# A change to a kernel

A Trainium2 kernel in raw Bass. Each change is traced through the code before it is run; then its result is given, and at the end why.

## The inputs

From the reference program:

~~~python
kernel_name = 'mk_xattn_ffn_d1_seqx_r8_d2ed59'
~~~

The reference program's inputs, by name, type and shape:

~~~text
x: float32 [8, 128, 256]
ctx_2048: float32 [8, 128, 256]
L0_xattn_Wq: float32 [256, 256]
L0_xattn_Wk: float32 [64, 256]
L0_xattn_Wv: float32 [64, 256]
L0_xattn_Wfc: float32 [256, 256]
L0_xattn_bfc: float32 [256]
L0_ffn_Wr: float32 [64, 256]
L0_ffn_router_bias: float32 [64]
L0_ffn_affinity: float32 [64, 4]
L0_ffn_te_W1: float32 [128, 256]
L0_ffn_te_b1: float32 [128]
L0_ffn_te_W2: float32 [4, 128]
L0_ffn_te_b2: float32 [4]
L0_ffn_Wg: float32 [64, 256, 64]
L0_ffn_Wu: float32 [64, 256, 64]
L0_ffn_Wd: float32 [64, 64, 256]
L0_ffn_Sg: float32 [2, 256, 256]
L0_ffn_Su: float32 [2, 256, 256]
L0_ffn_Sd: float32 [2, 256, 256]
~~~

## The kernel

This version passes the check below. Parts that the changes do not touch are left out, as marked.

~~~python
from contextlib import ExitStack
import concourse.bass as bass
from concourse import mybir
F32 = mybir.dt.float32
F32R = mybir.dt.float32r
I32 = mybir.dt.int32
ACT = mybir.ActivationFunctionType
ALU = mybir.AluOpType
AX_X = mybir.AxisListType.X
P = 128
B, T, D = 8, 128, 256
NC = D // P
# ... lines 13 to 18 left out
E, F = 64, 64
TOPK = 4
# ... lines 21 to 25 left out
SHARED_UNITS = N_SHARED * H_SHARED // P
SHARED_STEPS = 2 * SHARED_UNITS
EARLY = 3
EPS = 1e-5
SCALE = float(HD) ** -0.5
GUARD = 1e-8
FAR = 3.0e38
GROUP = 64
STATIC = E // 2
DYNAMIC = 32
GRPS = STATIC + DYNAMIC
# ... lines 37 to 43 stand in the diff
CHOICE = ("logits with bias", "eight largest", "four largest struck out", "chosen")
PLACES = ("groups", "whole groups", "room", "room added", "ends", "new places", "kept", "moved", "started", "places so far",
          "fits", "apart", "apart where it fits", "in new groups", "slots", "slots of the chosen", "slots by token",
          "rows of the slots")
GATE = ("domain logits", "their maximum", "domain logits less their maximum",
        "one over the domains' sum", "half the domain shares", "logits without the domains' share", "shares by domain",
# ... lines 50 to 60 stand in the diff
          ident_d, out):
    x_slots = nc.dram_tensor("x_slots", (SLOTS, D), F32, kind="Internal").ap()
    y_slots = nc.dram_tensor("y_slots", (SLOTS, D), F32, kind="Internal").ap()
    with ExitStack() as stack:
        def sb(name, shape, dt=F32):
            return stack.enter_context(nc.sbuf_tensor(name, shape, dt))
        def sem(name):
            return stack.enter_context(nc.semaphore(name))
        bank = [stack.enter_context(nc.psum_tensor(f"bank{i}", [P, 512], F32)) for i in range(8)]
# ... lines 70 to 73 left out
        R_ps, N_ps, M_ps = [MA[:, 0:HW], MB[:, 0:HW]], [MA[:, HW:], MB[:, HW:]], MB
        XT_ps, GU_ps, HT_ps, Y_ps = [MA, MB], bank[0:2], bank[2:4], bank[4:6]
# ... lines 76 to 83 left out
        wlo_at = nc.sbuf_base
# ... lines 85 to 88 left out
        w_at = nc.sbuf_base
        w_all = sb("w_all", [P, E * BLOCK])
        def carve(name, begin):
            at = [begin]
            def take(n, dt=F32):
                piece = nc.alloc_sbuf_tensor_at(f"{name}_{at[0]}", [P, n], dt, offset=at[0])
                at[0] += 4 * n
                return piece[:]
            return take
        of_low = carve("before_wlo", wlo_at + 4 * 2 * 3 * D)
        wq_n = of_low(NC * D).rearrange("p (c d) -> p c d", c=NC)
        wfc_n = of_low(NC * D).rearrange("p (c d) -> p c d", c=NC)
        wkv_n = of_low(D)
        w1_n = of_low(D)
        of_w = carve("before_w", w_at + 4 * FIRST_EXPERTS * BLOCK)
        wqT = sb("wqT", [P, NC * D])
        wfcT = sb("wfcT", [P, NC * D])
        wkvT = sb("wkvT", [P, NC * P])
        wrT = sb("wrT", [P, NC * E])
        wrT_hl = sb("wrT_hl", [P, NC, 2, E], F32R)
        w1T = sb("w1T", [P, NC * P])
        w2T = sb("w2T", [P, ND])
# ... lines 111 to 115 left out
        x_all = sb("x_all", [P, B * D])
        ctx_all = of_w(B * D)
# ... lines 118 to 128 left out
        xn = of_w(D)
        xcT = of_w(2 * D)
        qrep = [of_w(HEADS * STRIP, F32R) for i in range(2)]
        krep = of_w(GROUPS * STRIP, F32R)
        qT = [of_w(NG * J * T, F32R) for i in range(2)]
        kT = [of_w(NG * SG * T, F32R) for i in range(2)]
        HALF_STRIP = STRIP // NG
        Vw = [of_w(NG * (HALF_STRIP + SG * STRIP)).rearrange("p (G s) -> p G s", G=NG) for i in range(2)]
        v_sb = sb("v_sb", [P, GROUPS * HD])
        mx = [sb(f"mx{i}", [P, HEADS]) for i in range(2)]
        Pr_all = of_w(GROUPS * J * T)
        Pr = [Pr_all[:, g * J * T:(g + 1) * J * T] for g in range(GROUPS)]
        O_sb = of_w(J * T)
        rec = sb("rec", [P, HEADS])
# ... lines 143 to 149 stand in the diff
        td = sb("td", [B, ND])
        tdm = sb("tdm", [B, 1])
        tds = sb("tds", [B, 1])
        tdr = sb("tdr", [B, 1])
# ... lines 154 to 159 left out
        sil_at = nc.sbuf_base
        sil = [sb(f"sil{i}", [P, HALF]) for i in range(2)]
        of_sil = carve("before_sil", sil_at)
        zrow = of_sil(HALF)[:, 0:D]
        wr_n = of_sil(D)[0:E, :]
        w2_n = of_sil(P)[0:ND, :]
        aff_n = of_sil(ND)[0:E, :]
# ... lines 167 to 170 left out
        ex = of_raw(B * E)
        inc = of_raw(B * E)
        sm = of_raw(B * E)
# ... lines 174 to 177 left out
        top = sb("top", [P, B, TOPK + 8])
# ... lines 179 to 185 left out
        sm8 = sb("sm8", [P, B, 8])
        idx = sb("idx", [P, B * TOPK], I32)
        lmax = sb("lmax", [P, B])
        z_all = sb("z_all", [P, B])
        z_top = sb("z_top", [P, B])
        wk = sb("wk", [P, B * TOPK])
        before = sb("before", [P, 1])
# ... lines 193 to 198 stand in the diff
        tri = sb("tri", [P, P], F32R)
        ones = sb("ones", [P, P], F32R)
        of_hi = carve("after_whi", whi_at)
        of_lo = carve("after_wlo", wlo_at)
# ... lines 203 to 215 stand in the diff
        ctx_first, ctx_rest = sem("ctx_first"), sem("ctx_rest")
        raw_in = [sem(f"raw_in{i}") for i in range(2)]
# ... lines 218 to 223 stand in the diff
        pe_T1, pe_PJ, pe_QKT, pe_S, pe_qm0, pe_qm1, pe_ST, pe_PV, pe_OT, pe_AT, pe_FC, pe_XT = (
            sem(f"pe_{n}") for n in ("T1", "PJ", "QKT", "S", "qm0", "qm1", "ST", "PV", "OT", "AT", "FC", "XT"))
        pe_lg, pe_h1, pe_td, pe_tdT, pe_dom, pe_rank, pe_map = (
            sem(f"pe_{n}") for n in ("lg", "h1", "td", "tdT", "dom", "rank", "map"))
        pe_G, pe_U, pe_D = (sem(f"pe_{n}") for n in ("G", "U", "D"))
        pe_x, pe_gu, pe_hT, pe_y = (sem(f"pe_{n}") for n in ("x", "gu", "hT", "y"))
        a_w, a_xcT, a_qkv, a_V, a_kT, a_qT, a_qm, a_exp, a_O, a_attnT, a_x2hi = (
            sem(f"a_{n}") for n in ("w", "xcT", "qkv", "V", "kT", "qT", "qm", "exp", "O", "attnT", "x2hi"))
        a_h1, a_td, a_ex, a_sil, a_hhi, a_whi = (sem(f"a_{n}") for n in ("h1", "td", "ex", "sil", "hhi", "whi"))
        a_xs, a_sil2, a_hT, a_copy = (sem(f"a_{n}") for n in ("xs", "sil2", "hT", "copy"))
        (v_w, v_stats, v_xn, v_lo, v_qT, v_max, v_mhi, v_ml, v_qm, v_rec, v_norm, v_x2, v_x2n, v_x2lo, v_ident, v_zero) = (
            sem(f"v_{n}") for n in ("w", "stats", "xn", "lo", "qT", "max", "mhi", "ml", "qm", "rec", "norm",
                                    "x2", "x2n", "x2lo", "ident", "zero"))
        v_gate, v_su, v_h, v_hlo, v_z = (sem(f"v_{n}") for n in ("gate", "su", "h", "hlo", "z"))
# ... lines 238 to 243 stand in the diff
                return 0 <= k < B
            for n in range(FIRST_N, LAST_N + 1):
                body(n, n % 2, has)
        SPLIT_AT = {-1: (0, 1), 0: (2,), 1: (3,)}
# ... lines 248 to 253 stand in the diff
            if isinstance(value, int) and value <= 0:
                return
            eng.wait_ge(s, value)
        block = stack.enter_context(nc.Block())
        @block.sync
        def _(sp):
            sp.dma_start(x_all[:, 0:D], x[0]).then_inc(x_first, 16)
            sp.dma_start(ident[:], ident_d).then_inc(arrived["ident"], 16)
            sp.dma_start(wq_n[:], Wq.rearrange("(a p) i -> p a i", p=P)).then_inc(arrived["wq"], 16)
            sp.dma_start(ctx_all[:, 0:D], ctx[0]).then_inc(ctx_first, 16)
            sp.dma_start(wkv_n[0:64, :], Wk).then_inc(arrived["wkv"], 16)
            sp.dma_start(wkv_n[64:128, :], Wv).then_inc(arrived["wkv"], 16)
            sp.dma_start(x_all[:, D:].rearrange("p (b d) -> p b d", b=B - 1),
                         x[1:B].rearrange("b p d -> p b d")).then_inc(x_rest, 16)
            sp.dma_start(ctx_all[:, D:].rearrange("p (b d) -> p b d", b=B - 1),
                         ctx[1:B].rearrange("b p d -> p b d")).then_inc(ctx_rest, 16)
            sp.dma_start(wfc_n[:], Wfc.rearrange("(a p) i -> p a i", p=P)).then_inc(arrived["wfc"], 16)
            sp.dma_start(wr_n[:], Wr).then_inc(arrived["wr"], 16)
            sp.dma_start(w1_n[:], W1).then_inc(arrived["w1"], 16)
            sp.dma_start(w2_n[:], W2).then_inc(arrived["w2"], 16)
            sp.dma_start(aff_n[:], aff).then_inc(arrived["aff"], 16)
            sp.dma_start(bfc_b[:], bfc.rearrange("(a n) -> a n", a=1).broadcast_to([P, D])).then_inc(arrived["bfc"], 16)
            sp.dma_start(b1_c[:], b1.rearrange("(p a) -> p a", a=1)).then_inc(arrived["b1"], 16)
            sp.dma_start(b2_b[:], b2.rearrange("(a n) -> a n", a=1).broadcast_to([B, ND])).then_inc(arrived["b2"], 16)
            sp.dma_start(rbias_b[:], rbias.rearrange("(a n) -> a n", a=1).broadcast_to([P, E])).then_inc(arrived["rbias"], 16)
            def load_unit(i, gate_up, down):
                for m in range(2):
                    dst = raw[i][:, m * D:(m + 1) * D]
                    sp.dma_start(dst.rearrange("p (c f) -> p c f", c=NC), gate_up[m]).then_inc(raw_in[i], 16)
                sp.dma_start(raw[i][:, 2 * D:3 * D], down).then_inc(raw_in[i], 16)
            def shared(u):
                s, h = divmod(u, H_SHARED // P)
                cols = slice(h * P, (h + 1) * P)
                return ([w[s, :, cols].rearrange("(p c) f -> p c f", c=NC) for w in (Sg, Su)],
# ... lines 288 to 302 stand in the diff
            sp.wait_ge(g_zero, 1)
            for q in range(8):
                sp.wait_ge(pe_FC, q // 2 + 1)
                n_ = SLOTS // 8
                sp.dma_start(x_slots[q * n_:(q + 1) * n_].rearrange("(g p) d -> p g d", p=P),
                             zrow[:].rearrange("p (a d) -> p a d", a=1).broadcast_to([P, n_ // P, D])).then_inc(zero_in, 16)
            for k in range(FIRST_EXPERTS // 8):
                sp.wait_ge(pe_FC, 5 + k)
                load_experts(k)
            sp.wait_ge(v_x2, B)
            for k in range(FIRST_EXPERTS // 8, E // 8):
                load_experts(k)
            def load_slots(g):
                i = g % x_tiles
                wait(sp, pe_x, g - x_tiles + 1)
                sp.dma_start(xt[i][:], x_slots[g * P:(g + 1) * P, :]).then_inc(xt_in[i], 16)
            def store_slots(g):
                sp.wait_ge(v_y, g + 1)
                sp.dma_start(y_slots[g * P:(g + 1) * P, :], ysb[g % 3]).then_inc(y_stored[g % 3], 16)
# ... lines 322 to 339 stand in the diff
        def _(pool):
            for tile, value in ((moment_of[:, :, 0], 0.5), (moment_of[:, :, 1], 1.0 / D), (moment_of[:, :, 2], 0.25),
                                (eps[:], EPS), (minus_half[:], -0.5), (zeros[:], 0.0)):
                last = nc.gpsimd.memset(tile, value)
            last.then_inc(g_const, 1)
            add, sub, mul = ALU.add, ALU.subtract, ALU.mult
            def deviations(lo, hi, before):
                r = slice(lo, hi)
                done = [before]
                def step(out_, a, b, op):
                    nc.gpsimd.tensor_tensor(out_, a, b, op).then_inc(g_ln, 1)
                    done[0] = done[0] + 1
                    pool.wait_ge(g_ln, done[0])
                step(terms[:, r, 0:2], stats[:, r, 0, 1:3], stats[:, r, 1, 1:3], add)
# ... lines 354 to 364 left out
            def keep_rows(k):
                nc.gpsimd.tensor_copy(x_all[:, bass.ds(k * D, D)], x2n[:]).then_inc(g_x2, 1)
            def body(n, odd, has):
                if n_is(n, FIRST_N):
# ... lines 369 to 387 left out
                    nc.gpsimd.memset(cap[:, 0:E], float(GROUP)).then_inc(g_const, 1)
                    pool.wait_ge(v_stats, 2)
                    deviations(1, B, LN_STEPS)
                if has(n - 2):
                    k = n - 2
                    pool.wait_ge(v_stats, k + 3)
                    wait(pool, v_x2n, k)
                    deviations(LN2, LN2 + 1, LN_STEPS * (k + 2))
                if has(n) and (not isinstance(n, int) or has(n + 2)):
                    pool.wait_ge(pe_qm1, n + 1)
                    m = minus_maxima(odd, 0, 2)
                    nc.gpsimd.tensor_tensor(m, zeros[:], zeros[:], ALU.add).then_inc(g_clear, 1)
# ... lines 400 to 402 left out
                if n_is(n, 0):
                    pool.wait_ge(x_rest, 16)
                    pool.wait_ge(arrived["bfc"], 16)
                    for b in range(B):
                        nc.gpsimd.tensor_tensor(xb_all[:, b * D:(b + 1) * D], x_all[:, b * D:(b + 1) * D], bfc_b[:],
                                                ALU.add).then_inc(g_xb, 1)
# ... lines 409 to 416 left out
            for b in range(B):
                if b % HB == 0:
                    pool.wait_ge(v_gate, gate_step(("rows of the slots", b // HB)))
                for k in range(TOPK):
# ... lines 421 to 426 stand in the diff
                    pool.wait_ge(y_stored[i], 16 * ((last - i + 2) // 3))
                wait(pool, v_out, b - 2)
                for k in range(TOPK):
                    nc.gpsimd.indirect_dma_start(
                        out=got[b % 3][:, k * D:(k + 1) * D], out_offset=None, in_=y_slots[0:last * P],
                        in_offset=bass.IndirectOffsetOnAxis(ap=idx[:, b * TOPK + k:b * TOPK + k + 1], axis=0)).then_inc(got_in[b % 3], 16)
        @block.scalar
        def _(act):
            copy, exp = ACT.Copy, ACT.Exp
            act.wait_ge(pe_w, 2)
            nc.scalar.activation(wkvT[:], bank[1][:, 0:NC * P], copy).then_inc(a_w, 1)
            def weights_hi(i, u, n_raw):
                act.wait_ge(raw_in[i], n_raw)
                nc.scalar.activation(whi[u][:, 0:2 * D], raw[i][:, 0:2 * D], copy).then_inc(a_whi, 1)
                nc.scalar.activation(whi[u][:, 2 * D:], raw[i][:, 2 * D:], copy).then_inc(a_whi, 1)
            def silu(v, i):
                act.wait_ge(pe_G, v + 1)
                wait(act, v_su, v - 1)
# ... lines 445 to 447 left out
            def hidden_hi(v, i):
                act.wait_ge(v_h, v + 1)
                wait(act, pe_D, v - 1)
                nc.scalar.activation(hhi[i][:], hh[i][:], copy).then_inc(a_hhi, 1)
            def body(n, odd, has):
                if has(n + 1):
                    k = n + 1
                    act.wait_ge(pe_QKT, 3 * k + 1)
                    wait(act, pe_ST, 8 * k - 8)
# ... lines 457 to 464 left out
                    nc.scalar.activation(qT[1 - odd][:, 0:J * T], MA[:], copy).then_inc(a_qT, 1)
                for g in range(GROUPS):
                    if has(n):
                        act.wait_ge(pe_ST, 8 * n + g + 1)
                        wait(act, pe_PV, 2 * n - 1 + g // SG)
                        nc.scalar.activation(Pr[g], ST_ps[g % 2][:], exp, scale=SCALE).then_inc(a_exp, 1)
# ... lines 471 to 473 left out
                    if g == 1 and has(n):
                        act.wait_ge(pe_qm1, n + 1)
                        nc.scalar.activation(qT[odd][:, J * T:], O_ps[1][:], copy).then_inc(a_qm, 1)
# ... lines 477 to 481 left out
                    if g == 2 and has(n + 1):
# ... lines 483 to 486 left out
                        nc.scalar.activation(
                            Vw[1 - odd][:, :, HALF_STRIP:].rearrange("p G (s r) -> p G s r", s=SG)[:, :, :, 0:HD],
                            v_sb[:].rearrange("p (G s d) -> p G s d", G=NG, s=SG), copy).then_inc(a_V, 1)
                    if g == 3 and has(n + 2):
                        k = n + 2
                        act.wait_ge(pe_T1, k + 1)
                        wait(act, pe_PJ, k)
                        nc.scalar.activation(xcT[:], O_ps[0][:], copy).then_inc(a_xcT, 1)
                    if g == 4 and has(n - 2):
# ... lines 496 to 498 left out
                        nc.scalar.activation(x2hi[:, :, bass.ds(k * T, T)], O_ps[1][:, 0:D].rearrange("p (c t) -> p c t", c=NC),
                                             copy).then_inc(a_x2hi, 1)
                    if g == 4 and has(n - 1):
                        act.wait_ge(pe_AT, n)
                        wait(act, pe_FC, n - 1)
                        nc.scalar.activation(attnT[:], MB[:, 0:D], copy).then_inc(a_attnT, 1)
                    if g == 5 and has(n + 2):
                        k = n + 2
                        act.wait_ge(pe_PJ, k + 1)
                        wait(act, pe_QKT, 3 * k)
                        wait(act, a_V, k)
# ... lines 510 to 515 left out
                        nc.scalar.activation(qv[:, :, 0:4:2, :],
                                             MA[:, 0:D].rearrange("p (h a d) -> p h a d", h=HEADS, a=1)
                                             .broadcast_to([P, HEADS, 2, HD]), copy).then_inc(a_qkv, 1)
                    if g == 7 and n_is(n, -2):
                        act.wait_ge(pe_w, 3)
                        nc.scalar.activation(wfcT[:], MB[:], copy).then_inc(a_w, 1)
            def evac_O(k):
                act.wait_ge(pe_PV, 2 * k + 2)
                wait(act, pe_OT, k)
                nc.scalar.activation(O_sb[:], O_ps[0][:], copy).then_inc(a_O, 1)
# ... lines 526 to 531 left out
            act.wait_ge(v_gate, gate_step("domain logits less their maximum"))
            nc.scalar.activation(td[:], td[:], exp, accum_out=tds[:, 0:1]).then_inc(a_td, 1)
            for v in range(EARLY, SHARED_STEPS):
                silu(v, v % 2)
                hidden_hi(v, v % 2)
            act.wait_ge(v_gate, gate_step("less the largest logit"))
            for b in range(B):
                last = nc.scalar.activation(ex[:, b * E:(b + 1) * E], lg[:, b, :], exp, bias=lmax[:, b:b + 1],
                                            accum_out=z_all[:, b:b + 1])
            last.then_inc(a_ex, 1)
            def slots_turned(g):
                act.wait_ge(pe_x, g + 1)
                wait(act, pe_gu, g - 1)
                nc.scalar.activation(xTs[g % 2], XT_ps[g % 2][:, 0:D], copy).then_inc(a_xs, 1)
            def slots_silu(g):
                act.wait_ge(pe_gu, g + 1)
                wait(act, v_h2, g - 1)
                nc.scalar.activation(sil2[g % 2], GU_ps[g % 2][:, 0:F], ACT.Silu).then_inc(a_sil2, 1)
# ... lines 550 to 574 stand in the diff
        def _(dve):
            for i in range(2):
                nc.vector.memset(kT[i][:].bitcast(F32), 0.0).then_inc(v_zero, 1)
            def statistics(slot, row):
                return nc.vector.bn_stats(stats[:, slot].rearrange("p a s -> p (a s)"), row)
# ... lines 580 to 585 left out
            def constants():
                dve.wait_ge(g_const, 6)
                nc.vector.tensor_scalar(tri[:], col[:], row[:, 0:1], None, ALU.is_gt)
                nc.vector.tensor_scalar(ones[:], col[:], 0.0, 1.0, ALU.mult, ALU.add)
                nc.vector.tensor_scalar(limit[:], row[:], float(GROUP), float(FIRST_DYNAMIC + 1), ALU.mult, ALU.add).then_inc(v_const, 1)
            def layernorm(slot, src, dst, done):
                nc.vector.tensor_scalar(dst, src, moments[:, bass.ds(slot, 1), 0], rstd[:, bass.ds(slot, 1)],
                                        ALU.subtract, ALU.mult).then_inc(done, 1)
            def maximum(k, par, g):
                dve.wait_ge(pe_S, 8 * k + g + 1)
                nc.vector.tensor_reduce(mx[par][:, J * g:J * g + J], S_ps[g % 2][:].rearrange("p (j t) -> p j t", j=J),
                                        AX_X, ALU.max).then_inc(v_max, 1)
            def normalise(k):
# ... lines 599 to 602 left out
                wait(dve, pe_AT, k)
# ... lines 604 to 610 left out
            def hidden(v, h):
                dve.wait_ge(pe_U, v + 1)
                dve.wait_ge(a_sil, v + 1)
                nc.vector.tensor_tensor(hh[h][:], U_ps[:], sil[h][:], ALU.mult).then_inc(v_su, 1)
                dve.wait_ge(v_su, v + 1)
# ... lines 616 to 619 left out
            def body(n, odd, has):
                k1 = n + 1
                if n_is(n, FIRST_N):
                    dve.wait_ge(x_first, 16)
                    statistics(0, x_all[:, 0:D]).then_inc(v_stats, 1)
                if has(n - 2):
                    k = n - 2
                    dve.wait_ge(x_rest, 16)
                    wait(dve, g_ln, LN_STEPS * (k + 2))
                    dve.wait_ge(v_x2, k + 1)
                    statistics(LN2, xb_all[:, bass.ds(k * D, D)]).then_inc(v_stats, 1)
# ... lines 631 to 633 left out
                if has(n + 2):
                    k = n + 2
                    dve.wait_ge(g_ln, LN_STEPS * (1 if n_is(k, 0) else 2))
                    wait(dve, pe_T1, k)
                    layernorm(k, x_all[:, bass.ds(k * D, D)], xn[:], v_xn)
                if has(k1):
                    dve.wait_ge(pe_QKT, 3 * k1 + 3)
                    wait(dve, pe_ST, 8 * k1 - 8)
# ... lines 642 to 702 left out
                if has(n - 1):
# ... lines 704 to 707 left out
                    row = xb_all[:, bass.ds(k * D, D)]
                    nc.vector.tensor_tensor(row, MB[:, 0:D], row, ALU.add).then_inc(v_x2, 1)
            iterations(dve, body)
            steps = []
            def step(name, ins):
                steps.append(name)
                ins.then_inc(v_gate, 1)
                dve.wait_ge(v_gate, gate_step(name))
# ... lines 716 to 752 left out
            def choose(h):
# ... lines 754 to 756 left out
                for i in range(HB):
                    ins = nc.vector.max(top[:, h * HB + i, TOPK:], lbx[:, i, 0:E])
                step(("eight largest", h), ins)
                for i in range(HB):
                    ins = nc.vector.match_replace(rep[:, i, :], top[:, h * HB + i, 0:8], lbx[:, i, :], -FAR)
                step(("four largest struck out", h), ins)
                step(("chosen", h), nc.vector.tensor_tensor(by_batch(sel[:, columns(h)]), rep[:, :, 0:E], lbx[:, :, 0:E], ALU.not_equal))
            def place(h):
# ... lines 765 to 778 left out
                at = moved[:, :, 0:1]
# ... lines 780 to 782 left out
                step(("places so far", h), nc.vector.tensor_tensor_scan(
                    current[:].rearrange("p e b -> p (e b)"), keep[:].rearrange("p e b -> p (e b)"),
                    wfcT[:, 0:E * (HB + 1)], 0.0, ALU.mult, ALU.add))
# ... lines 786 to 788 left out
                step(("apart where it fits", h), nc.vector.tensor_tensor(t2[:], t2[:], t1[:], ALU.mult))
                step(("in new groups", h), nc.vector.tensor_tensor(t1[:], rank, places[:], ALU.add))
                step(("slots", h), nc.vector.tensor_tensor(t1[:], t1[:], t2[:], ALU.add))
                step(("slots of the chosen", h), nc.vector.tensor_tensor(sm[:, columns(h)], t1[:], sel[:, columns(h)].bitcast(F32), ALU.mult))
                for b in range(h * HB, (h + 1) * HB):
                    ins = nc.vector.max(sm8[:, b, :], sm[:, b * E:(b + 1) * E])
                step(("slots by token", h), ins)
                step(("rows of the slots", h), nc.vector.tensor_scalar(
                    idx[:].rearrange("p (b k) -> p b k", k=TOPK)[:, batches(h)], sm8[:, batches(h), 0:TOPK], -1.0, None, ALU.add))
            def groups_to_experts():
                n_ = 2 * DYNAMIC
                step("which pairs are before", nc.vector.tensor_scalar(cap[0:n_, 0:B * E], inc[0:n_, :], limit[0:n_, 0:1], None,
                                                                       ALU.is_le))
# ... lines 802 to 825 stand in the diff
                    b = half * HB + 2 * i
                    rows = xb_all[:, b * D:(b + 2) * D]
                    nc.vector.tensor_tensor(rows, ACC[half][i][:], rows, ALU.add).then_inc(v_z, 1)
            hidden(2, 0)
# ... lines 830 to 847 left out
            hidden(6, 0)
            hidden_low(6, 0)
            hidden(7, 1)
            hidden_low(7, 1)
# ... lines 852 to 859 stand in the diff
                up = GU_ps[g % 2][:, F:2 * F].rearrange("p (a f) -> p a f", a=1).broadcast_to([P, 2, F])
                nc.vector.tensor_tensor(h2[g % 2].rearrange("p (a f) -> p a f", a=2), up,
                                        sil2[g % 2].rearrange("p (a f) -> p a f", a=1).broadcast_to([P, 2, F]),
                                        ALU.mult).then_inc(v_h2, 1)
# ... lines 864 to 900 stand in the diff
            def turn(out_, in_):
                k = in_.shape[0]
                return nc.tensor.transpose(out_, in_, ident[0:k, 0:k])
            def turn_parts(out_, in_):
# ... lines 905 to 921 left out
            def gate_weights():
                for n_ in ("wr", "w1", "w2", "aff"):
                    pe.wait_ge(arrived[n_], 16)
# ... lines 925 to 930 left out
            def rows(s):
                return slice(s * STRIP, (s + 1) * STRIP)
            def product(out_, w_hi, w_lo, r_hi, r_lo, chunks, first, last_):
                n_ = 3 * len(chunks)
                i = 0
                for c in chunks:
                    for w, r in ((w_hi, r_hi), (w_hi, r_lo), (w_lo, r_hi)):
                        ins = mm(out_, w(c), r(c), start=(first and i == 0), stop=(last_ and i == n_ - 1))
                        i += 1
                return ins
            def gate_or_up(v, half, i, m):
                t = slice(half * HALF, (half + 1) * HALF)
                bank_, free, done = ((G_ps, a_sil, pe_G), (U_ps, v_su, pe_U))[m]
                wait(pe, free, v)
# ... lines 945 to 960 left out
            def shared_down(v):
                half, u = divmod(v, SHARED_UNITS)
                h = v % 2
                if v == SHARED_UNITS:
                    pe.wait_ge(v_gate, gate_step("logits without the domains' share"))
# ... lines 966 to 972 left out
                last.then_inc(pe_D, 1)
            def body(n, odd, has):
# ... lines 975 to 987 left out
                def scores_by_key(g):
                    G = g // SG
# ... lines 990 to 1146 left out
            def domains_logits():
                pe.wait_ge(a_h1, 1)
                mm(MB[0:B, 0:ND], h1T[:], w2T[:], start=True, stop=True).then_inc(pe_td, 1)
            def domains_turn():
                pe.wait_ge(v_gate, gate_step("half the domain shares"))
                turn(MA[0:ND, 0:B], tdn[:]).then_inc(pe_tdT, 1)
            def domains_share():
                pe.wait_ge(v_gate, gate_step("shares for every token"))
# ... lines 1155 to 1157 left out
            def ranks(h):
                pe.wait_ge(v_gate, gate_step(("chosen", h)))
# ... lines 1160 to 1173 left out
            def tiles_in_a_row():
                pe.wait_ge(v_gate, gate_step("offsets of the tiles"))
                n_ = 2 * DYNAMIC
                mm(M_ps[0:1, 0:n_].rearrange("p (q g) -> p q g", q=2), offset[0:n_, :],
                   ident[0:n_, 0:n_].rearrange("p (g q) -> p q g", q=2), start=True, stop=True).then_inc(pe_map, 1)
# ... lines 1179 to 1181 left out
            for v in range(EARLY, SHARED_STEPS):
# ... lines 1183 to 1186 left out
            shared_down(SHARED_STEPS - 1)
            tiles_in_a_row()
            def turn_slots(g):
                pe.wait_ge(xt_in[g % x_tiles], 16 * (g // x_tiles + 1))
                wait(pe, a_xs, g - 1)
# ... lines 1192 to 1210 stand in the diff
                if g == 0:
                    pe.wait_ge(v_su, SHARED_STEPS)
# ... lines 1213 to 1224 stand in the diff
                pe.wait_ge(v_h2, g + 1)
                wait(pe, a_hT, g - 1)
                wait(pe, v_hT, g + 1 if g > 1 else 0)
                if g == 0:
                    pe.wait_ge(v_z, 2)
                turn(HT_ps[g % 2][:, 0:P], h2[g % 2]).then_inc(pe_hT, 1)
            def slots_down(g):
                pe.wait_ge(a_hT, g + 1)
                pe.wait_ge(v_hT, g + 3)
# ... lines 1234 to 1257 stand in the diff
def kernel(**inputs):
    import numpy as _np
    import concourse.bacc as _bacc
    from concourse import mybir as _mybir
# ... lines 1262 to 1270 left out
~~~

## The check

Each version is built for the chip and then run in the instruction-level simulator with its race detector on. The run must end, and the outputs must be finite and agree with the reference within bounds. A version can fail by a data race, a semaphore race, a deadlock, NaN or inf, wrong values, a read of memory that it has not written, or a refusal by the build. The simulator fills memory that was never written with NaN and refuses most reads of bytes that still belong to an earlier tile.

## Change 1, to the kernel above

~~~diff
--- before.py
+++ after.py
@@ -37,7 +37,8 @@
 SLOTS = GRPS * P
 FIRST_DYNAMIC = E * GROUP
 ROUND = 8388608.0
-BLOCK = 2 * NC * F + P
+GU = 2 * NC * F
+BLOCK = GU + P
 FIRST_EXPERTS = 24
 HB = B // 2
 HW = HB * E
@@ -50,11 +51,13 @@
         "shares for every token",
         "logits", "largest logit", "less the largest logit") + tuple(
             (name, h) for h, names in ((0, CHOICE), (1, CHOICE), (0, PLACES), (1, PLACES)) for name in names) + (
-        "which pairs are before", "pairs before", "pairs as integers", "experts of the tiles", "offsets of the tiles", "offsets in a row",
+        "which pairs are before", "pairs before", "pairs as integers", "experts of the tiles", "offsets of the tiles", "offsets in a row", "rows of their experts",
         "exp of the chosen", "their sum",
         "guarded sum", "one over it", "weights of the slots")
 LN_STEPS = 7
-COMBINE_AT = tuple(t for t in (STATIC + 4 * (b + 1) + 9 for b in range(B)) if t < GRPS + 3)
+SILENT = 14
+SUM_AT = {STATIC + 4 * (b + 1) + SILENT + k: (b, k) for b in range(B) for k in range(TOPK)}
+WD_AHEAD, WD_RING = 3, 8
 def gate_step(name):
     return GATE.index(name) + 1
 def build(nc, x, ctx, Wq, Wk, Wv, Wfc, bfc, Wr, rbias, aff, W1, b1, W2, b2, Wg, Wu, Wd, Sg, Su, Sd,
@@ -143,7 +146,9 @@
         attn = of_w(D)
         attnT = of_w(D)
         x2n = sb("x2n", [P, D])
+        x2hi_at = nc.sbuf_base
         x2hi = sb("x2hi", [P, NC, TOK], F32R)
+        x2lo_at = nc.sbuf_base
         x2lo = sb("x2lo", [P, NC, TOK], F32R)
         xmT = sb("xmT", [P, NC, B])
         h1T = sb("h1T", [P, B])
@@ -193,6 +198,7 @@
         pair = sb("pair", [P, 2], I32)
         offset = sb("offset", [P, 1])
         erow = sb("erow", [1, 2 * DYNAMIC], I32)
+        drow = sb("drow", [1, 2 * DYNAMIC], I32)
         col = sb("col", [P, P])
         row = sb("row", [P, 1])
         limit = sb("limit", [P, 1])
@@ -203,13 +209,15 @@
         got = [of_hi(TOPK * D) for i in range(3)]
         of_hi = carve("weights_whi", whi_at)
         same = of_hi(B * TOPK * E)
-        of_sil = carve("after_sil", sil_at)
-        w_copy = [of_sil(BLOCK) for i in range(5)]
+        of_sil, of_x2hi, of_x2lo = carve("after_sil", sil_at), carve("after_x2hi", x2hi_at), carve("after_x2lo", x2lo_at)
+        first_gu = [of_sil(GU) for i in range(16)] + [of_x2hi(GU) for i in range(8)] + [of_x2lo(GU) for i in range(8)]
         ysb = [of_lo(D) for i in range(3)]
         xTs = [of_lo(D) for i in range(2)]
         sil2 = [of_lo(F) for i in range(2)]
         h2 = [of_lo(P) for i in range(2)]
-        hTs = [of_lo(2 * P) for i in range(2)]
+        hTs = [of_lo(P) for i in range(2)]
+        second_gu = [of_lo(GU) for i in range(4)]
+        wd_ring = [x_all[:, i * D:(i + 1) * D] for i in range(WD_RING)]
         NW = ["ident", "wq", "wkv", "wfc", "wr", "w1", "w2", "aff", "bfc", "b1", "b2", "rbias"]
         arrived = {n: sem(f"arrived_{n}") for n in NW}
         x_first, x_rest = sem("x_first"), sem("x_rest")
@@ -218,6 +226,7 @@
         zero_in, x_scattered, out_stored = sem("zero_in"), sem("x_scattered"), sem("out_stored")
         w_in = [sem(f"w_in{i}") for i in range(8)]
         xt_in = [sem(f"xt_in{i}") for i in range(x_tiles)]
+        wd_in = [sem(f"wd_in{i}") for i in range(WD_RING)]
         y_stored = [sem(f"y_stored{i}") for i in range(3)]
         got_in = [sem(f"got_in{i}") for i in range(3)]
         pe_w = sem("pe_w")
@@ -238,6 +247,7 @@
         v_const, v_h2, v_hT, v_y, v_out, v_sum = (sem(f"v_{n}") for n in ("const", "h2", "hT", "y", "out", "sum"))
         g_const, g_xb, g_ln, g_clear, g_wlo, g_x2, g_zero = (
             sem(f"g_{n}") for n in ("const", "xb", "ln", "clear", "wlo", "x2", "zero"))
+        g_copy = sem("g_copy")
         FIRST_N, LAST_N = -2, B + 1
         def iterations(eng, body):
             def has(k):
@@ -248,6 +258,12 @@
         SCORES_AT = ((0,), (1,), (2,), (3,), (4,), (5, 6), (7,), ())
         def minus_maxima(i, lo, hi):
             return qrep[i][:].rearrange("p (h r d) -> p h r d", h=HEADS, r=4)[:, :, 3, lo:hi]
+        def gate_up_of(e):
+            return w_all[:, e * GU:(e + 1) * GU]
+        def down_of(pair):
+            chunk, i = divmod(pair, 4)
+            begin = E * GU + ((E // 8 - 1 - chunk) * 4 + i) * D
+            return w_all[:, begin:begin + D]
         def n_is(n, value):
             return isinstance(n, int) and n == value
         def wait(eng, s, value):
@@ -288,15 +304,15 @@
                         Sd[s, h * P:(h + 1) * P, :])
             for u in range(2):
                 load_unit(u, *shared(u))
-            blocks = w_all[:].rearrange("p (e w) -> p e w", e=E)
             def load_experts(k):
                 e = slice(8 * k, 8 * k + 8)
+                gate_up = w_all[:, 8 * k * GU:8 * (k + 1) * GU].rearrange("p (e m w) -> p e m w", e=8, m=2)
                 for m, w in enumerate((Wg, Wu)):
-                    sp.dma_start(blocks[:, e, m * NC * F:(m + 1) * NC * F],
-                                 w[e].rearrange("e (p c) f -> p e (c f)", c=NC)).then_inc(w_in[k], 16)
-                for h in range(NC):
-                    sp.dma_start(blocks[h * F:(h + 1) * F, e, 2 * NC * F:],
-                                 Wd[e, :, h * P:(h + 1) * P].rearrange("e f d -> f e d")).then_inc(w_in[k], 16)
+                    sp.dma_start(gate_up[:, :, m, :], w[e].rearrange("e (p c) f -> p e (c f)", c=NC)).then_inc(w_in[k], 16)
+                begin = E * GU + (E // 8 - 1 - k) * 4 * D
+                for q in range(2):
+                    sp.dma_start(w_all[q * F:(q + 1) * F, begin:begin + 4 * D].rearrange("p (e d) -> p e d", e=4),
+                                 Wd[8 * k + q:8 * k + 8:2].rearrange("e f d -> f e d")).then_inc(w_in[k], 16)
             for u in range(2, SHARED_UNITS):
                 sp.wait_ge(g_wlo, u - 1)
                 load_unit(u % 2, *shared(u))
@@ -322,18 +338,29 @@
             def store_out(b):
                 sp.wait_ge(v_out, b + 1)
                 sp.dma_start(out[b], xb_all[:, b * D:(b + 1) * D]).then_inc(out_stored, 16)
+            experts_down = Wd.rearrange("e f d -> (e f) d")
+            def load_down(g):
+                j, i = g - STATIC, (g - STATIC) % WD_RING
+                wait(sp, pe_y, g - WD_RING + 1 if j >= WD_RING else 0)
+                at = nc.values_load_multi_w_load_instructions(
+                    drow[0:1, 2 * j:2 * j + 2], engines=[mybir.EngineType.SP], min_val=0, max_val=(E - 1) * F)[1]
+                for q in range(2):
+                    sp.dma_start(wd_ring[i][q * F:(q + 1) * F, :], experts_down[bass.ds(at[q], F), :]).then_inc(wd_in[i], 16)
             sp.wait_ge(x_scattered, 16 * B * TOPK)
             for g in range(x_tiles - 1):
                 load_slots(g)
-            for t in range(GRPS + 3):
+            sp.wait_ge(v_gate, gate_step("rows of their experts"))
+            for t in range(GRPS + 6):
                 if t + x_tiles - 1 < GRPS:
                     load_slots(t + x_tiles - 1)
-                if 0 <= t - 3:
-                    store_slots(t - 3)
-                if t - 3 in COMBINE_AT:
-                    store_out(COMBINE_AT.index(t - 3))
+                if STATIC <= t + WD_AHEAD < GRPS:
+                    load_down(t + WD_AHEAD)
+                if 0 <= t - 6:
+                    store_slots(t - 6)
+                if t - 3 < GRPS + 2 and SUM_AT.get(t - 3, (0, 0))[1] == TOPK - 1:
+                    store_out(SUM_AT[t - 3][0])
             for b in range(B):
-                if b >= len(COMBINE_AT) or COMBINE_AT[b] + 3 >= GRPS + 3:
+                if STATIC + 4 * (b + 1) + SILENT + TOPK - 1 >= GRPS + 2:
                     store_out(b)
             sp.wait_ge(out_stored, 16 * B)
         @block.gpsimd
@@ -421,6 +448,14 @@
                     nc.gpsimd.indirect_dma_start(
                         out=x_slots[:], out_offset=bass.IndirectOffsetOnAxis(ap=idx[:, b * TOPK + k:b * TOPK + k + 1], axis=0),
                         in_=x_all[:, b * D:(b + 1) * D] if b < B - 1 else x2n[:], in_offset=None).then_inc(x_scattered, 16)
+            pool.wait_ge(v_gate, gate_step("rows of their experts"))
+            pool.wait_ge(pe_D, SHARED_STEPS)
+            for k in range(E // 8):
+                pool.wait_ge(w_in[k], 64)
+            at = nc.values_load_multi_w_load_instructions(
+                erow[0:1, 0:DYNAMIC], engines=[mybir.EngineType.Pool], min_val=0, max_val=(E - 1) * GU)[1]
+            for j in range(DYNAMIC):
+                nc.gpsimd.tensor_copy(first_gu[j], w_all[:, bass.ds(at[j], GU)]).then_inc(g_copy, 1)
             for b in range(B):
                 last = STATIC + (DYNAMIC // B) * (b + 1)
                 for i in range(3):
@@ -550,25 +585,30 @@
             def hidden_turned(g):
                 act.wait_ge(pe_hT, g + 1)
                 wait(act, pe_y, g - 1)
-                nc.scalar.activation(hTs[g % 2][0:F, 0:P], HT_ps[g % 2][0:F, 0:P], copy).then_inc(a_hT, 1)
+                if g == 0:
+                    act.wait_ge(v_hT, 2)
+                nc.scalar.activation(hTs[g % 2][0:F, 0:GROUP], HT_ps[g % 2][0:F, 0:GROUP], copy).then_inc(a_hT, 1)
             def second_weights(g):
                 if g == STATIC:
                     act.wait_ge(pe_D, SHARED_STEPS)
-                    act.wait_ge(v_su, SHARED_STEPS)
-                wait(act, pe_y, g - 4 if g >= STATIC + 5 else 0)
-                nc.scalar.activation(w_copy[g % 5], w_all[:, bass.ds(at[g - STATIC], BLOCK)], copy).then_inc(a_copy, 1)
-            act.wait_ge(v_gate, gate_step("offsets in a row"))
-            at = nc.values_load_multi_w_load_instructions(
-                erow[0:1, DYNAMIC:2 * DYNAMIC], engines=[mybir.EngineType.Activation], min_val=0, max_val=(E - 1) * BLOCK)[1]
-            for k in range(E // 8):
-                act.wait_ge(w_in[k], 64)
-            for t in range(GRPS + 2):
+                    for k in range(E // 8):
+                        act.wait_ge(w_in[k], 64)
+                wait(act, pe_gu, g - 3 if g >= STATIC + 4 else 0)
+                nc.scalar.activation(second_gu[g % 4], w_all[:, bass.ds(at[g - STATIC], GU)], copy).then_inc(a_copy, 1)
+            at = []
+            for t in range(GRPS + 3):
                 if t < GRPS:
                     slots_turned(t)
+                if 0 <= t - 3:
+                    hidden_turned(t - 3)
                 if 0 <= t - 1 < GRPS:
                     slots_silu(t - 1)
-                if 0 <= t - 2 < GRPS:
-                    hidden_turned(t - 2)
+                if t == 0:
+                    act.wait_ge(v_gate, gate_step("rows of their experts"))
+                if t < DYNAMIC:
+                    at.append(nc.values_load_multi_w_load_instructions(
+                        erow[0:1, DYNAMIC + t:DYNAMIC + t + 1], engines=[mybir.EngineType.Activation],
+                        min_val=0, max_val=(E - 1) * GU)[1][0])
                 if STATIC <= t + 1 < GRPS:
                     second_weights(t + 1)
         @block.vector
@@ -802,24 +842,36 @@
                 step("pairs before", nc.vector.tensor_reduce(before[0:n_, :], cap[0:n_, 0:B * E], AX_X, ALU.add))
                 step("pairs as integers", nc.vector.tensor_copy(pair[0:n_, 0:1], before[0:n_, 0:1]))
                 step("experts of the tiles", nc.vector.tensor_scalar(pair[0:n_, 1:2], pair[0:n_, 0:1], E - 1, None, ALU.bitwise_and))
-                step("offsets of the tiles", nc.vector.tensor_scalar(offset[0:n_, :], pair[0:n_, 1:2], float(BLOCK), None, ALU.mult))
+                step("offsets of the tiles", nc.vector.tensor_scalar(offset[0:n_, :], pair[0:n_, 1:2], float(GU), None, ALU.mult))
                 dve.wait_ge(pe_map, 1)
                 step("offsets in a row", nc.vector.tensor_copy(erow[:], M_ps[0:1, 0:2 * DYNAMIC]))
-            def weights():
-                dve.wait_ge(a_ex, 1)
-                for b in range(B):
-                    for k in range(TOPK):
-                        ins = nc.vector.scalar_tensor_tensor(
-                            out=same[:, (b * TOPK + k) * E:(b * TOPK + k + 1) * E], in0=sm[:, b * E:(b + 1) * E], scalar=sm8[:, b, k:k + 1], in1=ex[:, b * E:(b + 1) * E],
-                            op0=ALU.is_equal, op1=ALU.mult, accum_out=wk[:, b * TOPK + k:b * TOPK + k + 1])
-                step("exp of the chosen", ins)
+                step("rows of their experts", nc.vector.tensor_scalar(
+                    drow[:].rearrange("p (g q) -> p q g", q=2), M_ps[0:1, 0:2 * DYNAMIC].rearrange("p (q g) -> p q g", q=2),
+                    float(F) / GU, None, ALU.mult))
+            def weight(i):
+                if i == 0:
+                    dve.wait_ge(a_ex, 1)
+                b, k = divmod(i, TOPK)
+                return nc.vector.scalar_tensor_tensor(
+                    out=same[:, i * E:(i + 1) * E], in0=sm[:, b * E:(b + 1) * E], scalar=sm8[:, b, k:k + 1],
+                    in1=ex[:, b * E:(b + 1) * E], op0=ALU.is_equal, op1=ALU.mult, accum_out=wk[:, i:i + 1])
+            def weights(t):
                 by_token = wk[:].rearrange("p (b k) -> p b k", k=TOPK)
-                step("their sum", nc.vector.tensor_reduce(z_top[:], by_token, AX_X, ALU.add))
-                step("guarded sum", nc.vector.scalar_tensor_tensor(out=z_all[:], in0=z_all[:], scalar=GUARD, in1=z_top[:],
-                                                                   op0=ALU.mult, op1=ALU.add))
-                step("one over it", nc.vector.reciprocal(z_top[:], z_all[:]))
-                step("weights of the slots", nc.vector.tensor_tensor(
-                    by_token, by_token, z_top[:].rearrange("p (b a) -> p b a", a=1).broadcast_to([P, B, TOPK]), ALU.mult))
+                i = t - 1
+                if 0 <= i < B * TOPK - 1:
+                    weight(i)
+                elif i == B * TOPK - 1:
+                    step("exp of the chosen", weight(i))
+                elif i == B * TOPK:
+                    step("their sum", nc.vector.tensor_reduce(z_top[:], by_token, AX_X, ALU.add))
+                elif i == B * TOPK + 1:
+                    step("guarded sum", nc.vector.scalar_tensor_tensor(out=z_all[:], in0=z_all[:], scalar=GUARD, in1=z_top[:],
+                                                                       op0=ALU.mult, op1=ALU.add))
+                elif i == B * TOPK + 2:
+                    step("one over it", nc.vector.reciprocal(z_top[:], z_all[:]))
+                elif i == B * TOPK + 3:
+                    step("weights of the slots", nc.vector.tensor_tensor(
+                        by_token, by_token, z_top[:].rearrange("p (b a) -> p b a", a=1).broadcast_to([P, B, TOPK]), ALU.mult))
             def rows_left(half):
                 dve.wait_ge(pe_D, SHARED_STEPS // 2 * (half + 1))
                 for i in range(2):
@@ -852,8 +904,9 @@
             rows_left(0)
             groups_to_experts()
             rows_left(1)
-            weights()
-            assert tuple(steps) == GATE, steps
+            for i in range(2):
+                nc.vector.memset(hTs[i][0:F, GROUP:], 0.0)
+                nc.vector.memset(hTs[i][F:, 0:GROUP], 0.0).then_inc(v_hT, 1)
             def slots_hidden(g):
                 dve.wait_ge(a_sil2, g + 1)
                 wait(dve, pe_hT, g - 1)
@@ -864,37 +917,34 @@
             def hidden_turned(g):
                 dve.wait_ge(pe_hT, g + 1)
                 wait(dve, pe_y, g - 1)
-                nc.vector.tensor_copy(hTs[g % 2][F:, P:], HT_ps[g % 2][F:, 0:P]).then_inc(v_hT, 1)
+                nc.vector.tensor_copy(hTs[g % 2][F:, GROUP:], HT_ps[g % 2][F:, GROUP:P]).then_inc(v_hT, 1)
             def slots_out(g):
                 dve.wait_ge(pe_y, g + 1)
                 if g >= 3:
                     dve.wait_ge(y_stored[g % 3], 16 * (g // 3))
                 nc.vector.tensor_copy(ysb[g % 3], Y_ps[g % 2][:, 0:D]).then_inc(v_y, 1)
-            def combine(b):
-                dve.wait_ge(got_in[b % 3], 16 * TOPK * (b // 3 + 1))
+            def combine(b, k):
+                if k == 0:
+                    dve.wait_ge(got_in[b % 3], 16 * TOPK * (b // 3 + 1))
+                else:
+                    dve.wait_ge(v_sum, (TOPK - 1) * b + k)
                 rows = xb_all[:, b * D:(b + 1) * D]
-                for k in range(TOPK):
-                    ins = nc.vector.scalar_tensor_tensor(out=rows, in0=got[b % 3][:, k * D:(k + 1) * D],
-                                                         scalar=wk[:, b * TOPK + k:b * TOPK + k + 1], in1=rows,
-                                                         op0=ALU.mult, op1=ALU.add)
-                    if k < TOPK - 1:
-                        ins.then_inc(v_sum, 1)
-                        dve.wait_ge(v_sum, (TOPK - 1) * b + k + 1)
-                ins.then_inc(v_out, 1)
-            for i in range(2):
-                nc.vector.memset(hTs[i][F:, 0:P], 0.0)
-                nc.vector.memset(hTs[i][0:F, P:], 0.0).then_inc(v_hT, 1)
-            for t in range(GRPS + 3):
+                nc.vector.scalar_tensor_tensor(out=rows, in0=got[b % 3][:, k * D:(k + 1) * D],
+                                               scalar=wk[:, b * TOPK + k:b * TOPK + k + 1], in1=rows,
+                                               op0=ALU.mult, op1=ALU.add).then_inc(v_sum if k < TOPK - 1 else v_out, 1)
+            for t in range(GRPS + 5):
+                if 0 <= t - 5:
+                    slots_out(t - 5)
+                if 0 <= t - 3 < GRPS:
+                    hidden_turned(t - 3)
+                if t in SUM_AT:
+                    combine(*SUM_AT[t])
+                weights(t)
                 if 0 <= t - 1 < GRPS:
                     slots_hidden(t - 1)
-                if 0 <= t - 2 < GRPS:
-                    hidden_turned(t - 2)
-                if 0 <= t - 3:
-                    slots_out(t - 3)
-                if t in COMBINE_AT:
-                    combine(COMBINE_AT.index(t))
-            for b in range(len(COMBINE_AT), B):
-                combine(b)
+            for t in range(GRPS + 5, max(SUM_AT) + 1):
+                combine(*SUM_AT[t])
+            assert tuple(steps) == GATE, steps
         @block.tensor
         def _(pe):
             mm = nc.tensor.matmul
@@ -1192,19 +1242,14 @@
                 if g == 0:
                     pe.wait_ge(v_gate, gate_step(("rows of the slots", 1)))
                 if g == 1:
-                    pe.wait_ge(v_gate, gate_step("offsets in a row"))
+                    pe.wait_ge(v_gate, gate_step("rows of their experts"))
                 for c in range(NC):
                     last = turn(XT_ps[g % 2][:, c * P:(c + 1) * P], xt[g % x_tiles][:, c:D:NC])
                 last.then_inc(pe_x, 1)
-            def parts_of(w):
-                return w.rearrange("p (m c f) -> p m c f", m=2, c=NC)
-            def weights_of(g, q):
+            def gate_up_weights(g, q):
                 if g < STATIC:
-                    e = 2 * g + q
-                    return w_all[:, e * BLOCK:(e + 1) * BLOCK]
-                if q == 0:
-                    return w_all[:, bass.ds(at[g - STATIC], BLOCK)]
-                return w_copy[g % 5]
+                    return gate_up_of(2 * g + q)
+                return first_gu[g - STATIC] if q == 0 else second_gu[g % 4]
             def slots_gate_up(g):
                 pe.wait_ge(a_xs, g + 1)
                 wait(pe, v_h2, g - 1)
@@ -1213,12 +1258,13 @@
                 if g < STATIC and g % 4 == 0:
                     pe.wait_ge(w_in[g // 4], 64)
                 if g >= STATIC:
+                    pe.wait_ge(g_copy, g - STATIC + 1)
                     pe.wait_ge(a_copy, g - STATIC + 1)
                 for c in range(NC):
                     for q in range(2):
                         last = mm(GU_ps[g % 2][q * GROUP:(q + 1) * GROUP, 0:P].rearrange("p (m f) -> p m f", m=2),
                                   xTs[g % 2][:, c * P + q * GROUP:c * P + (q + 1) * GROUP],
-                                  weights_of(g, q)[:, 0:2 * NC * F].rearrange("p (m c f) -> p m c f", m=2, c=NC)[:, :, c, :],
+                                  gate_up_weights(g, q).rearrange("p (m c f) -> p m c f", m=2, c=NC)[:, :, c, :],
                                   start=(c == 0), stop=(c == NC - 1))
                 last.then_inc(pe_gu, 1)
             def turn_hidden(g):
@@ -1234,24 +1280,19 @@
                 wait(pe, v_y, g - 1)
                 if g == 0:
                     pe.wait_ge(v_z, 4)
-                for h in range(NC):
-                    for q in range(2):
-                        last = mm(Y_ps[g % 2][q * GROUP:(q + 1) * GROUP, h * P:(h + 1) * P],
-                                  hTs[g % 2][:, h * P + q * GROUP:h * P + (q + 1) * GROUP],
-                                  weights_of(g, q)[:, 2 * NC * F:], start=True, stop=True)
-                last.then_inc(pe_y, 1)
-            pe.wait_ge(v_gate, gate_step("offsets in a row"))
-            at = nc.values_load_multi_w_load_instructions(
-                erow[0:1, 0:DYNAMIC], engines=[mybir.EngineType.PE], min_val=0, max_val=(E - 1) * BLOCK)[1]
-            for t in range(GRPS + 3):
+                if g >= STATIC:
+                    pe.wait_ge(wd_in[(g - STATIC) % WD_RING], 32 * ((g - STATIC) // WD_RING + 1))
+                mm(Y_ps[g % 2][:, 0:D], hTs[g % 2], down_of(g) if g < STATIC else wd_ring[(g - STATIC) % WD_RING],
+                   start=True, stop=True).then_inc(pe_y, 1)
+            for t in range(GRPS + 4):
                 if t < GRPS:
                     turn_slots(t)
-                if 0 <= t - 2 < GRPS:
-                    turn_hidden(t - 2)
+                if 0 <= t - 3 < GRPS:
+                    turn_hidden(t - 3)
                 if 0 <= t - 1 < GRPS:
                     slots_gate_up(t - 1)
-                if 0 <= t - 3:
-                    slots_down(t - 3)
+                if 0 <= t - 4:
+                    slots_down(t - 4)
 _INS = ["x", "ctx_2048", "L0_xattn_Wq", "L0_xattn_Wk", "L0_xattn_Wv", "L0_xattn_Wfc", "L0_xattn_bfc", "L0_ffn_Wr",
         "L0_ffn_router_bias", "L0_ffn_affinity", "L0_ffn_te_W1", "L0_ffn_te_b1", "L0_ffn_te_W2", "L0_ffn_te_b2",
         "L0_ffn_Wg", "L0_ffn_Wu", "L0_ffn_Wd", "L0_ffn_Sg", "L0_ffn_Su", "L0_ffn_Sd"]
~~~

### Trace

1. The diff, in order.
 - Constants: `GU = 2 * NC * F` is 256 and `BLOCK` stays 384. `FIRST_EXPERTS` stays 24. `SILENT`, `SUM_AT`, `WD_AHEAD` and `WD_RING` are new, and one GATE name is added.
 - SBUF: `x2hi_at`, `x2lo_at`, `drow`, `first_gu` (32 tiles), `second_gu` (4), `wd_ring` over `x_all`, and a smaller `hTs`. `w_copy` goes.
 - Semaphores: `wd_in[8]` and `g_copy`.
 - `gate_up_of` and `down_of` give a new layout of `w_all`, and `load_experts` fills it.
 - Sync: `load_down`, and a store loop three trips longer.
 - Pool: 32 copies into `first_gu`.
 - ScalarE: half-width `hTs` copies, `second_gu` copies, offsets loaded one per trip.
 - VectorE: `drow`, weights spread over the loop, `combine(b, k)`, zero memsets moved before the loop.
 - TensorE: new weight operands, one down matmul per tile, stages one trip later.

2. Layout of `w_all`. It has 64 * 384 = 24576 floats per partition. Gate and up of expert e sit at 256e, so all 64 fill 0..16384. Down of chunk k begins at 16384 + (7 - k) * 1024. Chunk 0 takes 23552..24576, chunk 1 takes 22528..23552, chunk 2 takes 21504..22528, and chunk 7 takes 16384..17408. `down_of(0)` gives 16384 + 7 * 4 * 256 = 23552, and pair 31 gives 16384 + 3 * 256 = 17152. Writer and reader agree. Rows 0..63 receive even experts and rows 64..127 odd ones, by `8 * k + q:8 * k + 8:2`. Each chunk still gives four increments of 16, which meets the wait for 64.

3. What else lives in those bytes while the loads run? The printed line is `of_w = carve("before_w", w_at + 4 * FIRST_EXPERTS * BLOCK)`, and the diff does not touch it. It starts at float 24 * 384 = 9216. In the old layout the first 24 experts filled exactly 0..9216, below every attention buffer. In the new layout their gate and up parts fill 0..6144, but their down parts fill 21504..24576.

4. Sizes of the attention buffers need the head constants, which are left out but fixed by printed lines.
 - `wkv_n[0:64, :]` receives Wk, so GROUPS * HD = 64. `pe_ST, 8 * n + g + 1` gives GROUPS = 8 and HD = 8.
 - `MA[:, 0:D]` split as (h d) gives HEADS = 32, so J = 4 and J * T = 512, one full bank.
 - `r=4` in `qrep` gives STRIP = 32. Four strips fill 128 partitions, so SG = 4 and NG = 2.

5. The carve is run by hand from 9216, with nothing assumed for the omitted lines 118 to 128. Any further `of_w` call there would only push later pieces up.
 - `ctx_all` to 11264, `xn` to 11520, `xcT` to 12032.
 - two `qrep` of 1024 to 14080, `krep` 256 to 14336.
 - two `qT` of 1024 to 16384, two `kT` of 1024 to 18432.
 - two `Vw` of 2 * (16 + 128) = 288 to 19008.
 - `Pr_all` of 4096 to 23104, `O_sb` to 23616, `attn` to 23872, `attnT` to 24128.
 The old room was 15360 floats and this sum is 14912, so the figures fit the passing kernel with 448 to spare. Down chunk 0 (23552..24576) therefore covers the end of `O_sb`, all of `attn` and all of `attnT`. Chunk 1 covers the end of `Pr_all` and most of `O_sb`. Chunk 2 lies inside `Pr_all`.

6. Does a wait hold those loads until attention ends? The Sync queue has `sp.wait_ge(pe_FC, 5 + k)` then `load_experts(k)` for k = 0, 1, 2. Only after those three comes `sp.wait_ge(v_x2, B)`. `pe_FC` counts one per batch: ScalarE's `attnT` copy for k = n - 1 waits for `pe_FC` at n - 1. At `pe_FC` = 5, batches 0..4 are projected and 5, 6, 7 are not. ScalarE then waits for `pe_AT` >= 6 and `pe_FC` >= 5 and writes `attnT` for batch 5, with no wait on `w_in`. The chunk 0 down DMA is released by the same `pe_FC` = 5. Nothing orders the DMA write against that ScalarE write or TensorE's read of `attnT` for the FC product. The same holds for `O_sb`, written by `evac_O`.

7. Could the overlap be harmless by timing? The DMA writes all 128 partitions of these columns, through its two halves. At `pe_FC` = 6, chunk 1 also writes into `Pr` and `O_sb` while batches 6 and 7 still pass through them. `a_exp` copies into `Pr[g]` wait only for `pe_ST` and `pe_PV`. ScalarE's printed `w_in` waits sit far later, in `second_weights`. The overlap is live on both sides and damage goes both ways: attention values become weights, or down weights become attention data. This one is a fault.

8. `first_gu`: 16 tiles from `sil_at`, eight in `x2hi` (2 * 1024 = 2048 floats, exactly 8 * 256) and eight in `x2lo`. Pool waits for `pe_D` at `SHARED_STEPS`, after which TensorE's shared products are complete, and for every `w_in` at 64. The erow offsets are registers loaded after the GATE step. TensorE waits `g_copy` at g - 31. That closes.

9. `wd_ring` overwrites `x_all`, read by the scatters. Sync has waited for `x_scattered` in full before `load_down(32)` at t = 29. Slot reuse at g = 40 waits for `pe_y` >= 33, that is tile 32 done. `wd_in` asks for 32 for the first use and 64 for g = 40; both DMAs of a use must land, and the next use starts only after `pe_y`. `drow` holds erow's values times 64/256, exact, put in pairs by tile, and its GATE step is awaited.

10. `hTs`: the memsets fill [0:64, 64:128] and [64:128, 0:64], ScalarE and VectorE fill the other quarters. `v_hT` at g + 3 counts two memsets plus the copy. The block-diagonal stationary tile gives both groups their own down weights. `second_gu` reuse at g = 36 waits `pe_gu` >= 33, tile 32 read. These hold.

11. Forecast: the certain fault is the early down loads against live `O_sb`, `attn`, `attnT` and `Pr_all`. It arises on every schedule at `pe_FC` = 5, long before the slot loop. Values would also be damaged, but unordered accesses come first under the race detector. The expected result is a data race on SBUF.

Verdict before the run: it fails with a data race (chance of passing: 4 in 100).

### Result

The version failed with a data race.

~~~text
RaceCondition: Single-core race (core 0)
WRITE(before_w_140960_66) without proper synchronization with prior op WRITE(w_all) that updates w_in0 to 48, but this WRITE only waited on w_in0 >= 0. The prior op is SDMA packets on HWDGE queue of SP (qSPDynamicHW) engines 0,1,2,3,4,5,6,7,8,9,10,11,12,13,14,15 (#39 on engine 0).
Prior Instruction I-181 :  SP DMACopy out=[dt.float32@w_all_set+23552:[[24576, 64], [256, 4], [1, 256]]] in=[dt.float32@in_L0_ffn_Wd_set:[[256, 64], [32768, 4], [1, 256]]] queue=qSPDynamicHW mode=Copy oob_is_err=True cce_op=AluOpType.bypass single_packet=False ant_dge_precooked=False  update:S[w_in0]+=16
Current Instruction I-2713 : ACT Activation wait:S[pe_OT]>=5 out=[dt.float32@before_w_140960_66_set:[[512, 128], [1, 512]]] in=[dt.float32@bank4_set:[[512, 128], [1, 512]], 0, 1, 0] func=ActivationFunctionType.Copy  update:S[a_O]++1
~~~

## Trying a fix

Steps 3 to 6 found it. `w_all_set+23552` is chunk 0's first down half, which takes `w_in0` to 48. `before_w_140960_66` is `O_sb`, written by `evac_O(5)` after `pe_OT` >= 5. The carve must start after 24 gate-up blocks, not 24 `BLOCK`s.

~~~diff
--- before.py
+++ after.py
@@ -104,5 +104,5 @@
         wkv_n = of_low(D)
         w1_n = of_low(D)
-        of_w = carve("before_w", w_at + 4 * FIRST_EXPERTS * BLOCK)
+        of_w = carve("before_w", w_at + 4 * FIRST_EXPERTS * GU)
         wqT = sb("wqT", [P, NC * D])
         wfcT = sb("wfcT", [P, NC * D])
~~~

The carve now begins at float 6144, where the first 24 experts' gate and up parts end. Its old room of 15360 floats reaches 21504, exactly where chunk 2's down part begins, so the three early loads miss it. Chunks 3 to 7 still wait for `v_x2` at `B`. The remaining risk is a hidden second fault, above all where `first_gu` runs over buffers allocated after `sil` on lines left out. That weighs little. Chance of passing: 90 in 100.

The patched version passed the check.

The pass confirms the overlap as the fault and shows no second one in the simulator; the patched version was not run on a chip. The patch cures it, adding no wait and giving up no part of the change. "The carve must start after 24 gate-up blocks" is too strong: holding the early down loads until `sp.wait_ge(v_x2, B)` would also do. The feared overrun past `sil` rests on left-out lines.

## Why change 1 failed

The rule is that a load and any compute access to the same bytes need an ordering between them, made by a wait or an explicit drain or by a chain of these. It comes from the message and the code. Before the change the early experts lay wholly below the attention buffers, so address alone kept them apart. A chip is likely harmed too, though not run: the Trainium skill's DMA page makes the completion semaphore the ordering a kernel author has, so weights or attention values can be overwritten.

The trace in hindsight. The forecast of a data race was right, and by the real cause. Steps 3, 5 and 6 decided it and hold. Two phrases in the summary of step 1 are inexact and do not bear on the fault: the zero memsets stood before the slot loop in the old version too, and on TensorE only `turn_hidden` and `slots_down` come one trip later, while `slots_gate_up` stays at t - 1. The sum in step 5 leaves out any piece carved on omitted lines; such pieces could add at most 448 floats, and `O_sb` would still meet chunk 0. Step 8 did not test what lies beside the 4096 floats carved from `sil_at`, since those lines are left out. The patched version keeps `first_gu`, `wd_ring` and `hTs`, so its pass supports steps 8 to 10 in the simulator only.

To carry over. When a change reorders the contents of a large buffer whose unused part hosts earlier data, recompute the byte range of every load issued while that data is live, and compare it with where the hosted pieces begin and end.
